# A change to a kernel

A Trainium2 kernel in raw Bass. Each change is traced through the code before it is run; then its result is given, and at the end why.

## The inputs

The reference program's inputs, by name, type and shape:

~~~text
x: float32 [2, 512, 256]
ctx_1024: float32 [2, 1024, 256]
mask_BxS2_if0: int32 [2, 1024]
g_xattn: float32 [4]
g_ffn: float32 [4]
L0_xattn_Wk: float32 [256, 256]
L0_xattn_bk: float32 [256]
L0_xattn_Wv: float32 [256, 256]
L0_xattn_bv: float32 [256]
L0_xattn_Wq: float32 [256, 256]
L0_xattn_bq: float32 [256]
L0_xattn_Woff: float32 [80, 256]
L0_xattn_boff: float32 [80]
L0_xattn_Wo: float32 [256, 256]
L0_xattn_bo: float32 [256]
L0_ffn_rhs: float32 [256, 256]
L1_xattn_Wq: float32 [16, 256, 8]
L1_xattn_Wk: float32 [16, 256, 8]
L1_xattn_Wv: float32 [16, 256, 8]
L1_xattn_Wo: float32 [128, 256]
L1_ffn_Wg: float32 [256, 8]
L1_ffn_bg: float32 [8]
L1_ffn_W1: float32 [8, 256, 1024]
L1_ffn_W2: float32 [8, 1024, 256]
L2_xattn_Wq: float32 [256, 256]
L2_xattn_bq: float32 [256]
L2_xattn_Wk: float32 [256, 256]
L2_xattn_bk: float32 [256]
L2_xattn_Wv: float32 [256, 256]
L2_xattn_bv: float32 [256]
L2_xattn_Wo: float32 [256, 256]
L2_xattn_bo: float32 [256]
L2_ffn_w1_w: float32 [1024, 256]
L2_ffn_w1_s: float32 [1024]
L2_ffn_w2_w: float32 [1024, 256]
L2_ffn_w2_s: float32 [1024]
L2_ffn_h1_w: float32 [1024, 1024]
L2_ffn_h1_s: float32 [1024]
L2_ffn_h2_w: float32 [1024, 1024]
L2_ffn_h2_s: float32 [1024]
L2_ffn_w3_w: float32 [256, 1024]
L2_ffn_w3_s: float32 [256]
L3_xattn_Wq: float32 [256, 32]
L3_xattn_bq: float32 [32]
L3_xattn_Wk: float32 [256, 32]
L3_xattn_bk: float32 [32]
L3_xattn_Wv: float32 [256, 32]
L3_xattn_bv: float32 [32]
L3_xattn_Wo: float32 [32, 256]
L3_xattn_bo: float32 [256]
L3_ffn_W_r: float32 [256, 256]
L3_ffn_W_k: float32 [256, 256]
L3_ffn_W_v: float32 [256, 256]
L3_ffn_mu_r: float32 [256]
L3_ffn_mu_k: float32 [256]
~~~

## The kernel

This version passes the check below. Parts that the changes do not touch are left out, as marked.

~~~python
from contextlib import ExitStack
import concourse.bass as bass
from concourse import mybir
F32 = mybir.dt.float32
BF16 = mybir.dt.bfloat16
F32R = mybir.dt.float32r
I32 = mybir.dt.int32
ALU = mybir.AluOpType
ACT = mybir.ActivationFunctionType
AX = mybir.AxisListType
P = 128
D = 256
DC = D // P
B = 2
S = 512
M = 1024
T = B * S
NT = T // P
QT = S // P
CT = B * M
NCT = CT // P
CH = 512
# ... lines 23 to 31 left out
ATT = {1: (16, 8, 256 ** -0.5), 2: (16, 16, 0.25), 3: (8, 4, 1.0 / float(32.0 ** 0.5))}
HG = 2
KT = M // P
PARTS = 2
# ... lines 36 to 41 left out
NGROUPS = {l: B * ATT[l][0] // HG for l in ATT}
GROUP0 = {l: sum(NGROUPS[i] for i in range(1, l)) for l in range(1, 5)}
EW = {l: ATT[l][0] * ATT[l][1] for l in ATT}
EC = {l: max(1, EW[l] // P) for l in ATT}
PREP0 = {l: sum(EC[i] * CT // CH for i in range(1, l)) for l in range(1, 5)}
QCH0 = {l: sum(EC[i] * T // CH for i in range(1, l)) for l in range(1, 5)}
GEN_STEPS = M // WIN - 1
GEN_LINKS = 10
def keys_and_queries(gi):
    firsts = sum(gi >= GROUP0[l] for l in ATT) if gi % KQ_BUFS == 0 else 0
    return 16 * (2 * HG * (gi // KQ_BUFS + 1) + HG * (PROD - 1) * firsts)
def cleared(l, g):
    return GROUP0[l] + l + (KQ_BUFS if l == 2 and g < KQ_BUFS else g + 1)
def contexts_read(l, g):
    return (GROUP0[l] + g) // 2 + 1 - (l - 1)
def chunk_rows(k):
    return chunk_of(k)[1]
def chunk_of(k):
    l = next(l for l in ATT if k < PREP0[l + 1])
    j = k - PREP0[l]
    return l, min(P, EW[l]), j // (CT // CH), j % (CT // CH)
LN_AT = {0: 0, 2: 1, 3: 2, 4: 3, 5: 4, 6: 5, 7: 6}
OUT_AT = {0: 0, 1: 1, 2: 2, 4: 3, 5: 4, 6: 5}
CTX_BANKS0 = {0: 0, 1: 2 * DC, 2: 2 * DC + 2 * EC[1], 3: 2 * DC + 2 * EC[1] + 2 * EC[2]}
HALVES = HG * QT * 2
LEAD = HALVES + 12
# ... lines 68 to 81 stand in the diff
CLEAR_SLOT = 1
CTX_SLOT = 4
XN0 = {s: s * NT for s in range(8)}
LATE_LOADS = 2 + 3 * 2 + 2 * 3
STORE_LAG = 3
PBUFS = 4
KCHUNKS = PREP0[4]
PREP_BANKS = (2, 3, 4, 5)
VW = sum(EW.values())
V0 = {l: sum(EW[i] for i in range(1, l)) for l in ATT}
RESTS = [0] * 6 + [1] * 3 + [2] * 6 + [1]
assert sum(RESTS) == KCHUNKS
KV_EARLY = (0, 1, 2, KT - 1)
LN0_BANKS = ((0, 1), (6, 7))
QT0_BANKS = ((6, 7), (0, 1))
FLAG_AT = QT
OUT0_BANKS = (6, 4)
QT_BANKS = (0, 1, 6, 7)
KV_FIRST = QT + 2
KV_SEQ = [b * KT + i for b in range(B) for i in (0, KT - 1, *range(1, QT + 1))] + [b * KT + i for b in range(B) for i in range(QT + 1, KT - 1)]
assert KCHUNKS == 2 * NT == NCT
def schedule(l):
    steps, turns, u, total = [], 0, 0, NGROUPS[l] * HALVES
    batch = NGROUPS[l] // B
    finish = {}
    for b in range(B - 1):
        first = NGROUPS[l] * KT - LEAD // HG + 1
        assert first > (b + 1) * batch * KT + CTX_SLOT
        for i, step in enumerate([("heads", (b, c)) for c in range(EC[l])] + [("out", (b, i)) for i in range(2)]):
# ... lines 111 to 114 left out
    def turn(kind, *what):
        nonlocal turns
        steps.append((kind, *what, turns))
        turns += 1
    def maxima(upto):
        nonlocal u
        while u < min(upto, total):
            turn("max", u)
            u += 1
            if u in LATE[l]:
                steps.append(LATE[l][u])
            if u % HALVES == 0:
                steps.append(("shift", u // HALVES - 1))
            if WARM_FROM <= u <= LEAD and u % HG == 0:
                steps.append(("warm",))
    def context(g):
        turn("context", g)
        steps.append(("normal", *steps[-1][1:]))
    for g in range(NGROUPS[l]):
        for kt in range(KT):
# ... lines 135 to 139 left out
            steps.append(("score", g, kt))
            maxima(LEAD + HG * sl)
            if sl % 2 and sl >= VALUES_LAG:
                steps.append(("values", (sl - VALUES_LAG) // KT, (sl - VALUES_LAG) % KT // 2))
            if kt == COPY_SLOT and g:
                steps.append(("copy", g - 1))
# ... lines 146 to 149 left out
            elif sl in finish:
                steps.append(finish[sl])
    steps += [("values", NGROUPS[l] - 1, m) for m in range((KT - VALUES_LAG + 1) // 2, KT // 2)] + [("copy", NGROUPS[l] - 1)]
    context(NGROUPS[l] - 1)
    steps.append(("tokens", 0))
# ... lines 155 to 158 left out
    return steps
# ... lines 160 to 168 left out
NF = F_GLU // P
# ... lines 170 to 173 left out
GLU_HALF = list(range(UP_CHUNKS + 2 * NF))
W3_FIRST = len(GLU_HALF)
GLU_ORDER = GLU_HALF[:-NF] + [W3_FIRST + i for i in range(W3_CHUNKS)] + GLU_HALF[-NF:] + GLU_HALF
# ... lines 177 to 186 left out
def glu_blocks(n):
    c = GLU_ORDER[n]
    return glu_half(n) * BLOCKS + ((c + 1) * UP_FS if c < UP_CHUNKS else NF + c + 1 - UP_CHUNKS)
def glu_buffer(n):
    return sum(c < W3_FIRST for c in GLU_ORDER[:n]) % 2
def build(nc, io):
    with ExitStack() as ctx:
# ... lines 194 to 201 left out
        kparts = {l: nc.dram_tensor(f"kparts{l}", [ATT[l][0] * ATT[l][1], PROD, CT], F32).ap() for l in ATT}
# ... lines 203 to 218 left out
        before = sb("before", [P, P], BF16)
# ... lines 220 to 235 left out
        class Region:
            def __init__(self, at=0):
                self.at = at
            def take(self, shape, dt=F32):
# ... lines 240 to 245 left out
                assert self.at <= ARENA, self.at
# ... lines 247 to 288 left out
        qp_mm, qp_hi, qp_lo = sem("qp_mm"), sem("qp_hi"), sem("qp_lo")
# ... lines 290 to 304 left out
        units_done, gathered = sem("units_done"), [sem(f"gathered{b}") for b in range(B)]
# ... lines 306 to 324 left out
        a_parts = [r.take([PARTS, CH], F32R) for _ in range(PBUFS)]
# ... lines 326 to 356 left out
        assert r3.at <= w0q_at
# ... lines 358 to 378 left out
        assert r.at <= KQ_AT - 2 * D
        TAIL_AT = ARENA - PARTS * CH
        QPH_AT = KQ_AT + (KQ_BUFS - 1) * M + KQ_BUFS * CH
        qph = [[Region(at + i * CH).take([CH], F32R) for i in range(PARTS)] for at in (TAIL_AT, QPH_AT)]
        after_att = QPH_AT + 2 * PARTS * CH
# ... lines 384 to 388 left out
        assert KQ_AT - 2 * D + E_MOE * 2 * D <= KQ_AT + (KQ_BUFS - 1) * M + CH
# ... lines 390 to 394 left out
        assert r.at <= KQ_AT - 2 * D
# ... lines 396 to 403 left out
        assert E_MOE == 2 ** 3
# ... lines 405 to 410 left out
        assert r.at <= TAIL_AT
        r = Region(GLU_WORDS)
        assert r.at >= after_att
# ... lines 414 to 418 left out
        assert r.at <= TAIL_AT
# ... lines 420 to 430 left out
        assert r.at <= KQ_AT
# ... lines 432 to 435 left out
        assert r.at <= end_l0
# ... lines 437 to 472 left out
        def glu_chunk_load(eng, n):
            eng.dma_start(g_raw[n % GLU_RAW], io["glu_w"][GLU_ORDER[n]]).then_inc(glu_raw[n % GLU_RAW], 16)
        @block.sync
        def _(sp):
# ... lines 477 to 497 left out
            def window(t, col, shift):
                b, i = t // QT, t % QT
                return bass.AP(tensor=kv_table.tensor, offset=kv_table.offset + (b * ROWS + i * P) * 2 * D + col * D + shift * WIN * 2 * D,
# ... lines 501 to 522 left out
            def general_windows(col, tiles):
                with sp.If(uncovered):
# ... lines 525 to 575 left out
            def first_queries(l):
                dh, k = ATT[l][1], QCH0[l]
                sp.wait_ge(kq_clear, cleared(l, 0))
                sp.wait_ge(qp_hi, k + 1)
                for h in range(HG):
                    for c in range(PARTS):
                        at = h * HALF_P + SHIFT_ROWS + c
                        sp.dma_start(Qc[0][at:at + PROD * (dh - 1) + 1:PROD].bitcast(F32), qph[k % 2][0][h * dh:(h + 1) * dh].bitcast(F32)).then_inc(kq_ld[0], 16)
            def queries_load(l, g):
# ... lines 585 to 589 left out
                k = QCH0[l] + b * EC[l] + g % (ATT[l][0] // HG) * HG * ATT[l][1] // P
                sp.wait_ge(qp_st[k % 2], 16 * PARTS * (k // 2 + 1))
# ... lines 592 to 598 left out
            def keys_stored(l):
                for i in range(PBUFS):
                    sp.wait_ge(prep_st[i], 16 * PARTS * (PREP0[l + 1] // PBUFS))
# ... lines 602 to 604 left out
            def attention_loads(l):
                ng = NGROUPS[l]
# ... lines 607 to 619 left out
            def moe_loads():
# ... lines 621 to 639 left out
                with sp.If(over):
# ... lines 641 to 651 left out
            def glu_loads():
                for n in range(GLU_RAW, len(GLU_ORDER)):
# ... lines 654 to 680 left out
        def _(pool):
# ... lines 682 to 732 left out
            def attention(l):
                shifts, contexts = GROUP0[l], 0
                for step in schedule(l):
                    if step[0] == "shift":
                        gi = GROUP0[l] + step[1]
                        pool.wait_ge(max_tr, gi + 1)
                        if gi >= 2:
                            pool.wait_ge(shift_ld[(gi - 2) % KQ_BUFS], 16 * SHIFT_ROWS * ((gi - 2) // KQ_BUFS + 1))
                        for r in range(P // SQ):
                            ch.link(pool.tensor_copy(mxq[0:HG * QT, r * SQ:(r + 1) * SQ], mxt[gi % 2][r * SQ:r * SQ + HG * QT, :]))
                        ch.link(pool.tensor_copy(shp[gi % 2][0][0:HG * QT], mxq[0:HG * QT]))
                        shifts = gi + 1
                        pool.tensor_tensor(shp[gi % 2][1][0:HG * QT], mxq[0:HG * QT], shp[gi % 2][0][0:HG * QT].bitcast(F32), ALU.subtract).then_inc(max_lo, 1)
                    elif step[0] == "score" and step[2] == CLEAR_SLOT and KQ_BUFS <= step[1] + 3 < NGROUPS[l]:
                        shift_rows(l, step[1] + 3, shifts, contexts)
                    elif step[0] == "normal" and step[1] < NGROUPS[l] - 1:
                        _, g, _ = step
                        n, dh = (GROUP0[l] + g) // 2, ATT[l][1]
                        b, h0 = g // (ATT[l][0] // HG), (g % (ATT[l][0] // HG) - 1) * HG
                        pool.wait_ge(ctx_read, contexts_read(l, g))
                        dst = xn[:, b * QT:(b + 1) * QT, h0 * dh:(h0 + 2 * HG) * dh].rearrange("p q (h e) -> p q h e", h=2 * HG)
                        sums = context_sums(l, n)
                        contexts = n + 1
                        ch.link(pool.tensor_tensor(rsum_p, sums[:, :, :, dh], bc(minus_one[:, 0:1].unsqueeze(2), [P, QT, 2 * HG]), ALU.pow))
                        pool.tensor_tensor(dst, sums[:, :, :, 0:dh], bc(rsum_p.unsqueeze(3), [P, QT, 2 * HG, dh]), ALU.mult).then_inc(norm_ready, 1)
                    elif step[0] == "variance":
                        inverse_deviation(2 * l + 1, [step[1]])
                        pool.wait_ge(rstd_ready, B * (2 * l + 1) + step[1] + 1)
# ... lines 761 to 764 left out
            for l in ATT:
                inverse_deviation(2 * l)
                attention(l)
# ... lines 768 to 775 left out
                if l == 1:
# ... lines 777 to 789 left out
                    for t in range(NT):
                        pool.indirect_dma_start(xn[:, t, :], None, slot_out, bass.IndirectOffsetOnAxis(slot_i[:, t:t + 1], 0)).then_inc(gathered[t // QT], 16)
        @block.scalar
        def _(act):
# ... lines 794 to 868 left out
            def store_parts(k):
                l, n, c, q = chunk_of(k)
                parts, rows = a_parts[k % PBUFS][0:n].bitcast(F32), kparts[l][c * P:c * P + n, :, q * CH:(q + 1) * CH]
                act.wait_ge(prepk_lo, k + 1)
                act.dma_start(rows[:, 0:PARTS], parts).then_inc(prep_st[k % PBUFS], 16)
                act.dma_start(rows[:, PARTS], parts[:, 0]).then_inc(prep_st[k % PBUFS], 16)
            def prepare(k):
# ... lines 876 to 879 left out
                if k >= PBUFS:
                    act.wait_ge(prep_st[k % PBUFS], 16 * PARTS * (k // PBUFS))
# ... lines 882 to 899 left out
            for i in range(PBUFS):
                act.wait_ge(prep_st[i], 16 * PARTS * (KCHUNKS // PBUFS))
# ... lines 902 to 913 left out
                act.activation(i8wT[:, i, :], bank[i][:, 0:D // 2].bitcast(BF16), ACT.Copy).then_inc(i8_qT, 1)
            act.wait_ge(i8_bc, 1)
            act.activation(i8sc_bc, bank[OUT0_BANKS[0]][:, 0:D], ACT.Copy).then_inc(i8_qT, 1)
            def i8_tokens_evac(b):
                for c in range(DC):
                    act.wait_ge(i8_tr, DC * (b + 1) + c + 1)
                    act.activation(i8xT[:, c, b * CH:(b + 1) * CH], bank[b * DC + c][:, 0:CH // 2].bitcast(BF16), ACT.Copy).then_inc(i8_qT, 1)
            def q_store(l, k, i):
                n, j = min(P, EW[l]), k - QCH0[l]
                q, c = j // EC[l], j % EC[l]
                act.wait_ge(qp_lo if i else qp_hi, k + 1)
                rows, copies = qparts[l][c * P:c * P + n, :, q * CH:(q + 1) * CH], 1 if i else PARTS
                act.dma_start(rows[:, PARTS:] if i else rows[:, 0:PARTS],
                              bc(qph[k % 2][i][0:n].bitcast(F32).unsqueeze(1), [n, copies, CH])).then_inc(qp_st[k % 2], 16)
            def first_rests(l):
                dh, k = ATT[l][1], QCH0[l]
                act.wait_ge(kq_clear, cleared(l, 0))
                act.wait_ge(qp_lo, k + 1)
# ... lines 932 to 938 stand in the diff
                if k >= 2:
                    act.wait_ge(qp_st[k % 2], 16 * PARTS * (k // 2))
                if l == 1:
                    ins = act.activation(qph[k % 2][0][0:n], bank[j][0:n], ACT.Copy)
# ... lines 943 to 949 stand in the diff
                if l == 2:
                    ln_evac(4, [0])
                    query_part(l, 0)
# ... lines 953 to 959 stand in the diff
                for step in schedule(l):
# ... lines 961 to 967 stand in the diff
                    elif step[0] == "normal" and step[1] < NGROUPS[l] - 1:
                        _, g, place = step
                        k = (GROUP0[l] + g) // 2
                        act.wait_ge(pv_tr, k + 1)
                        if k >= 2:
                            act.wait_ge(norm_ready, k - 1)
                        turned = bank[TURN_BANKS[place % 3]].rearrange("p (q h e) -> p q h e", q=QT, h=2 * HG)
                        act.activation(context_sums(l, k), turned[:, :, :, 0:dh + 1], ACT.Copy).then_inc(ctx_read, 1)
                    elif step[0] == "score":
                        _, g, kt = step
                        sl = (GROUP0[l] + g) * KT + kt
                        if sl >= PROBS:
                            act.wait_ge(pv_mm, (sl - PROBS) // 2 + 1)
                        act.wait_ge(st_mm, sl + 1)
                        act.activation(prob[sl % PROBS], st_bank[sl % 2][:], ACT.Exp, scale=scale).then_inc(exp_ready, 1)
                        if kt in WEIGHT_SLOTS and g >= WEIGHTS_AT:
                            i = (g - WEIGHTS_AT) * len(WEIGHT_SLOTS) + WEIGHT_SLOTS.index(kt)
                            if l == 1 and i < 4 * MOE_BUFS:
                                expert_part(act, i // 4, i % 4)
                            if l == 2 and i < 5 + GLU_RAW:
                                glu_first_load(act, i)
                    elif step[0] == "copy":
                        gi = GROUP0[l] + step[1]
                        act.wait_ge(pv_mm, KT // 2 * (gi + 1))
                        if gi >= 2:
                            act.wait_ge(pv_tr, gi // 2)
                        act.activation(pvs[gi % 2], bank[7][:, 0:D], ACT.Copy).then_inc(pv_evac, 1)
                    elif step[0] == "heads" and step[1][0] == B - 1:
                        _, (b, c), place = step
                        act.wait_ge(ctxT_mm, CTX_BANKS0[l] + b * EC[l] + c + 1)
                        act.activation(xnT[0:n, c, b * CH:(b + 1) * CH], bank[TURN_BANKS[place % 3]][0:n, :], ACT.Copy).then_inc(ctxT_ready, 1)
# ... lines 999 to 1006 stand in the diff
            act.activation(lge, lgs, ACT.Exp).then_inc(lg_exp, 1)
            act.wait_ge(prepv_mm, NCT + 1)
            for l in (2, 3):
                ins = act.activation(w[l]["bo"][:], bank[5][0:1, (l - 2) * D:(l - 1) * D], ACT.Copy)
            ins.then_inc(prepv_evac, 1)
            ups = FM // UP_PER_BANK
            def hidden(n, up, ready, down):
                for i in range(ups):
                    act.wait_ge(up, n * ups + i + 1)
                    if n >= 2 and i == 0:
                        act.wait_ge(down, n - 1)
                    act.activation(hid[n % 2][:, i * UP_PER_BANK:(i + 1) * UP_PER_BANK, :],
                                   bank[i % 4][:, 0:UP_PER_BANK * CAP].rearrange("p (f s) -> p f s", s=CAP), ACT.Relu).then_inc(ready, 1)
            def scan_loads(first, last):
                for n in range(first, min(last, GLU_CHUNKS)):
                    if n >= GLU_RAW:
                        act.wait_ge(scan_done, n - GLU_RAW + 1)
                    act.dma_start(scan_buf[n % GLU_RAW], io["glu_w"][n]).then_inc(glu_raw[n % GLU_RAW], 16)
# ... lines 1025 to 1030 left out
            with act.If(over):
                for j in range(OVER):
                    hidden(j, over_up, over_hid, over_down)
            attention(2)
# ... lines 1035 to 1050 left out
            query_part(3, 0)
# ... lines 1052 to 1058 left out
            attention(3)
# ... lines 1060 to 1068 left out
        def _(pe):
            def hold_clock(n, b):
                for _ in range(n):
                    pe.matmul(bank[b], identb[:], bc(identb[:].unsqueeze(1), [P, CH // P, P]), start=True, stop=True)
# ... lines 1073 to 1120 left out
            hold_clock(CTX_HOLD, 3)
# ... lines 1122 to 1193 left out
            ins.then_inc(i8_bc, 1)
            def i8_transposes(b):
                pe.wait_ge(i8_qT, DC)
                for t in range(b * QT, (b + 1) * QT):
                    pe.wait_ge(i8_xq, t + 1)
                    for c in range(DC):
                        ins = pe.transpose(bank[b * DC + c][:, 0:CH // 2].bitcast(BF16)[:, (t % QT) * P:(t % QT + 1) * P], i8xq[:, t, c * P:(c + 1) * P], identb[:])
                        if t % QT == QT - 1:
                            ins.then_inc(i8_tr, 1)
            def i8_products(b):
                pe.wait_ge(i8_qT, DC + 1 + (b + 1) * DC)
                pe.wait_ge(x_ready, QT * (b + 1))
                for t in range(b * QT, (b + 1) * QT):
                    for c in range(DC):
                        ins = pe.matmul(out0(t), i8xT[:, c, t * P:(t + 1) * P], i8wT[:, c, :], start=(c == 0), stop=(c == DC - 1))
                    if t % 2:
                        ins.then_inc(out_mm, 2)
            i8_transposes(0)
# ... lines 1212 to 1224 stand in the diff
                stage = 2 * l
                if l == 2:
                    ln_transposes(stage, [0])
                    for j in range(EC[l]):
                        query_product(l, j)
                    ln_transposes(stage, [1])
                    hold_clock(QUERY_HOLDS[l], 4)
                elif l == 1:
                    hold_clock(QUERY_HOLDS[l], 1)
                    pe.wait_ge(x_ready, stage * NT)
                order = schedule(l)
                rotation = [step for step in order if step[0] in ("max", "context", "heads", "out", "hold")]
                def bank_read(place):
                    step = rotation[place - len(TURN_BANKS)]
                    kind, what = step[0], step[1]
                    if kind == "hold":
                        return max_fin, GROUP0[l] + 1
                    if kind == "max":
# ... lines 1243 to 1247 left out
                    if what < NGROUPS[l] - 1:
# ... lines 1249 to 1266 left out
                def score(g, kt):
                    gi = GROUP0[l] + g
                    sl = gi * KT + kt
                    if sl == GROUP0[l] * KT:
                        pe.wait_ge(qp_lo, QCH0[l + 1])
# ... lines 1272 to 1294 left out
                def warm():
                    pe.wait_ge(pv_done, l)
                    pe.wait_ge(qp_lo, QCH0[l] + 1)
# ... lines 1298 to 1310 left out
                def turn_heads(which, place):
                    b, c = which
                    pe.wait_ge(norm_ready, (GROUP0[l] + (b + 1) * NGROUPS[l] // B) // 2)
# ... lines 1314 to 1328 left out
                        ins.then_inc(out_mm, 1)
                if l == 1:
                    pe.wait_ge(prepv_evac, NCT)
                for step in order:
                    if step[0] == "max":
                        row_max(*step[1:])
                    elif step[0] == "hold":
                        hold_bank(*step[1:])
                    elif step[0] == "warm":
                        warm()
                    elif step[0] == "score":
                        score(*step[1:])
                    elif step[0] == "values":
                        values(*step[1:])
                    elif step[0] == "context":
                        turn_context(*step[1:])
                    elif step[0] == "tokens":
                        ln_transposes(2 * l + 1, [step[1]])
# ... lines 1347 to 1353 stand in the diff
                        output(*step[1:])
            ln_transposes(2, [0])
            query_product(1, 0)
            i8_transposes(1)
            i8_products(1)
            attention(1)
            hold_clock(LN_HOLDS[3], 2)
            ln_transposes(3, [1])
            pe.wait_ge(xnT_ready, (LN_AT[3] + 1) * 4)
            pe.wait_ge(moe_small, 32)
            for t in range(NT):
                o = bank[6][:, t * E_MOE:(t + 1) * E_MOE]
                for i in range(DC):
                    ins = pe.matmul(o, xnT[:, i, t * P:(t + 1) * P], wg[:, i, :], start=(i == 0), stop=(i == DC - 1))
            ins.then_inc(lg_mm, 1)
            for l in (2, 3):
                o = bank[5][0:1, (l - 2) * D:(l - 1) * D]
                for c in range(EC[l]):
# ... lines 1372 to 1422 left out
            hold_clock(UNIT_HOLD, 2)
# ... lines 1424 to 1429 left out
                if e:
                    unit_turn_back(e - 1, unit_yT, unit_turn, unit_y)
                if e + 1 < E_MOE:
                    pe.wait_ge(unit_x[1], 16 * (E_MOE - 1))
                    unit_transposes(e + 1, unit_in[:, e + 1], unit_tr, unit_xT)
                unit_down_products(e, e % MOE_BUFS, unit_hid, unit_down, unit_yT)
            unit_turn_back(E_MOE - 1, unit_yT, unit_turn, unit_y)
            pe.wait_ge(over_ready, 1)
            over = pe.value_load(over_i[0:1, OVER:OVER + 1], min_val=0, max_val=1)
            with pe.If(over):
                pe.wait_ge(unit_y, E_MOE)
                for j in range(OVER):
                    pe.wait_ge(over_w, 48 * (j + 1))
                    unit_transposes(j, unit_in[:, 0], over_tr, over_xT)
                    unit_up_products(j, 0, over_up, over_hid, over_xT)
                    unit_down_products(j, 0, over_hid, over_down, over_yT)
                    unit_turn_back(j, over_yT, over_turn, over_y)
            pe.wait_ge(sum_ready, 4)
# ... lines 1448 to 1453 stand in the diff
            pe.wait_ge(xnT_ready, (LN_AT[5] + 1) * 4)
            def gated_unit(low_weights):
                def split_products(out, weights, tokens, weights_stay, first, last):
                    pairs = [(0, 0), (0, 1)] + [(1, 0)] * low_weights
                    for i, (a, b) in enumerate(pairs):
                        stationary, moving = (weights[a], tokens[b]) if weights_stay else (tokens[b], weights[a])
                        ins = pe.matmul(out, stationary, moving, start=(first and i == 0), stop=(last and i == len(pairs) - 1))
                    return ins
                for n, c in enumerate(GLU_ORDER):
                    if c >= W3_FIRST:
                        continue
                    h = glu_half(n)
                    pe.wait_ge(glu_split, n + 1)
                    wbuf = g_w[glu_buffer(n)]
                    if c < UP_CHUNKS:
                        pe.wait_ge(tokens_split, (h + 1) * DC)
                        for i in range(UP_FS):
                            f = c * UP_FS + i
# ... lines 1472 to 1480 left out
                    else:
# ... lines 1482 to 1492 left out
                        if (h, layer, f) == (1, 2, NF - 1):
                            query_product(3, 0)
                    if c == len(GLU_HALF) - 1:
                        if h == 0:
                            pe.wait_ge(glu_split, GLU_ORDER.index(W3_FIRST + W3_CHUNKS - 1) + 1)
# ... lines 1498 to 1506 left out
            low, no_low = (pe.value_load(low_flags[0:1, i:i + 1], min_val=0, max_val=1) for i in range(2))
            with pe.If(no_low):
                gated_unit(False)
            with pe.If(low):
                gated_unit(True)
            attention(3)
            hold_clock(LN_HOLDS[7], 2)
            ln_transposes(7, [1])
            hold_clock(MIX_HOLD, 4)
# ... lines 1516 to 1538 left out
        def _(dve):
# ... lines 1540 to 1552 left out
            def normalise_batch(stage, b):
                dve.wait_ge(var_ready, B * stage + b + 1)
                dve.wait_ge(rstd_ready, B * stage + b + 1)
                for t in range(b * QT, (b + 1) * QT):
                    dve.tensor_scalar(xn[:, t, :], x[:, t, :], mv[:, t, 0:1], rstd[:, t:t + 1], ALU.subtract, ALU.mult).then_inc(xn_ready, 1)
            def normalise(stage, first=0):
# ... lines 1559 to 1567 left out
                for b in range(first, B):
                    normalise_batch(stage, b)
# ... lines 1570 to 1585 left out
            normalise_batch(0, 0)
# ... lines 1587 to 1595 left out
            normalise_batch(0, 1)
# ... lines 1597 to 1648 left out
            def rest(k):
                l, n, c, q = chunk_of(k)
                dve.wait_ge(prepk_hi, k + 1)
                src, (hi, lo) = bank[PREP_BANKS[k % 4]][0:n, :], (a_parts[k % PBUFS][0:n, i] for i in range(PARTS))
# ... lines 1653 to 1658 left out
            def general(col, tiles, use):
# ... lines 1660 to 1663 left out
                for t in tiles:
# ... lines 1665 to 1670 left out
                    with dve.Fori(1, M // WIN) as s:
# ... lines 1672 to 1684 left out
                        assert done[0] == GEN_LINKS, done
# ... lines 1686 to 1782 left out
            links = ch.n
            with dve.If(all_covered):
# ... lines 1785 to 1787 left out
            ch.n = links
            with dve.If(some_uncovered):
# ... lines 1790 to 1793 left out
            assert ch.n == links_covered
# ... lines 1795 to 1836 left out
            normalise_batch(1, 0)
# ... lines 1838 to 1840 left out
            normalise_batch(1, 1)
            normalise_batch(2, 0)
            quantise(1)
            def split_queries(l, first, last):
                n = min(P, EW[l])
                for j in range(first, last):
                    k = QCH0[l] + j
                    dve.wait_ge(qp_hi, k + 1)
                    hi, lo = (v[0:n] for v in qph[k % 2])
                    if l == 1:
                        ins = dve.tensor_tensor(lo, bank[j][0:n], hi.bitcast(F32), ALU.subtract)
                    else:
                        ins = dve.scalar_tensor_tensor(lo, bank[j][0:n], w[l]["bq"][:, j % EC[l]:j % EC[l] + 1], hi.bitcast(F32), ALU.add, ALU.subtract)
                    ins.then_inc(qp_lo, 1)
            split_queries(1, 0, 1)
            add_i8(1)
            def clear_sums():
                dve.memset(bank[7], 0.0).then_inc(pv_done, 1)
# ... lines 1859 to 1873 stand in the diff
                    gi = GROUP0[l] + g
                    dve.wait_ge(max_mm, un + 1)
                    if uu % HALVES == 0 and gi >= 2:
                        dve.wait_ge(max_fin, gi - 1)
                    dve.tensor_reduce(mxh[gi % 2][:, col, hf:hf + 1], bank[TURN_BANKS[place % 3]], AX.X, ALU.max).then_inc(max_red, 1)
                    if uu % HALVES == HALVES - 1:
                        dve.wait_ge(max_red, un + 1)
                        if gi >= 2:
                            dve.wait_ge(max_tr, gi - 1)
                        dve.tensor_reduce(mxg[gi % 2][:, 0:HG * QT], mxh[gi % 2], AX.X, ALU.max).then_inc(max_fin, 1)
                def turn_max(g):
                    gi = GROUP0[l] + g
                    dve.wait_ge(max_fin, gi + 1)
                    if gi >= 2:
                        dve.wait_ge(max_lo, gi - 1)
                    dve.transpose(mxt[gi % 2], mxg[gi % 2]).then_inc(max_tr, 1)
                def normalise_context(g, place):
                    gi = GROUP0[l] + g
                    b, h0 = g // (H // HG), (g % (H // HG) - 1) * HG
                    dve.wait_ge(pv_tr, gi // 2 + 1)
                    turned = bank[TURN_BANKS[place % 3]].rearrange("p (q h e) -> p q h e", q=QT, h=2 * HG)
                    if gi >= 2:
                        dve.wait_ge(norm_ready, gi // 2)
# ... lines 1897 to 1903 stand in the diff
                        normalise_batch(2 * l, 1)
                    elif step[0] == "max":
                        reduce_half(*step[1:])
                    elif step[0] == "shift":
                        turn_max(step[1])
                    elif step[0] == "heads" and step[1][0] < B - 1:
                        _, (b, c), place = step
                        dve.wait_ge(ctxT_mm, CTX_BANKS0[l] + b * EC[l] + c + 1)
                        dve.tensor_copy(xnT[0:n, c, b * CH:(b + 1) * CH], bank[TURN_BANKS[place % 3]][0:n, :]).then_inc(ctxT_ready, 1)
                    elif step[0] == "normal" and step[1] == NGROUPS[l] - 1:
                        normalise_context(*step[1:])
                    elif step[0] == "out":
                        _, (b, i), place = step
                        t = b * QT + 2 * i
                        dve.wait_ge(out_mm, OUT_AT[2 * l] * NT + t + 2)
                        dve.scalar_tensor_tensor(x[:, t:t + 2, :], bank[TURN_BANKS[place % 3]].rearrange("p (j d) -> p j d", j=2), tgx[:, l:l + 1],
                                                 x[:, t:t + 2, :], ALU.mult, ALU.add).then_inc(x_ready, 2)
                        for k in range(t - i, t + 1):
                            statistics(2 * l + 1, k)
                    elif step[0] == "variance":
                        tile_statistics(2 * l + 1, (step[1] + 1) * QT - 1)
# ... lines 1925 to 1931 stand in the diff
            dve.wait_ge(moe_small, 32)
            ch.link(dve.tensor_tensor(lgs, lg, bc(bg.unsqueeze(1), [P, NT, E_MOE]), ALU.add))
            ch.link(dve.tensor_reduce(lgm, lgs, AX.X, ALU.max))
            dve.tensor_tensor(lgs, lgs, bc(lgm, [P, NT, E_MOE]), ALU.subtract).then_inc(lg_exp_in, 1)
            for e in range(E_MOE):
                dve.memset(unit_base[:, e:e + 1], float(CAP * e))
                dve.memset(first_best[:, e:e + 1], float(E_MOE - e))
            for k in range(OVER):
                dve.memset(limits[:, k], (k + 1) * CAP + 0.5)
            for i in range(3):
                ins = dve.memset(sums[i][:, 0:E_MOE], 0.0)
            ch.link(ins)
            dve.wait_ge(lg_exp, 1)
            ch.link(dve.tensor_reduce(lgz, lge, AX.X, ALU.add))
            ch.link(dve.reciprocal(lgz, lgz))
            ch.link(dve.tensor_tensor(lge, lge, bc(lgz, [P, NT, E_MOE]), ALU.mult))
            ch.link(dve.tensor_reduce(lgm, lge, AX.X, ALU.max))
            ch.link(dve.tensor_tensor(lgs, lge, bc(lgm, [P, NT, E_MOE]), ALU.is_ge))
# ... lines 1950 to 2023 left out
            with dve.If(over):
# ... lines 2025 to 2027 left out
                    copy_in(j, over_tr, over_xT, over_up)
                    copy_returned(j, over_down, over_yT, over_turn)
                    if j:
                        dve.wait_ge(over_st, 16 * j)
                    copy_out(j, unit_out[0], over_turn, over_y)
            dve.wait_ge(scan_done, GLU_CHUNKS)
            ch.link(dve.tensor_scalar(scan_bits, scan_bits, BF16_REST, None, ALU.bitwise_and))
            dve.tensor_reduce(low_sum, scan_bits, AX.X, ALU.max).then_inc(sum_ready, 1)
            dve.wait_ge(sum_mm, 3)
            dve.tensor_scalar(low_flags[:, 0:1], bank[6][0:1, 0:1], 0.5, None, ALU.is_gt).then_inc(flag_ready, 1)
            dve.tensor_scalar(low_flags[:, 1:2], bank[6][0:1, 0:1], 0.5, None, ALU.is_lt).then_inc(flag_ready, 1)
            clear_sums()
            for t in range(NT):
                dve.wait_ge(gathered[t // QT], 16 * QT)
                dve.scalar_tensor_tensor(x[:, t, :], xn[:, t, :], gate_tok[:, t:t + 1], x[:, t, :], ALU.mult, ALU.add).then_inc(x_ready, 1)
                if t % QT:
                    tile_statistics(4, t - 1)
                if t % QT == QT - 1:
# ... lines 2046 to 2052 stand in the diff
            def split_tokens(h):
                dve.wait_ge(xnT_ready, LN_AT[5] * 4 + 2 * (h + 1))
                cols = slice(h * CH, (h + 1) * CH)
                for c in range(DC):
                    split(xnT[:, c, cols], *(v[:, c, cols] for v in g_x)).then_inc(tokens_split, 1)
            def split_weights(n, low_weights):
                c = GLU_ORDER[n]
                dve.wait_ge(glu_raw[n % GLU_RAW], 16 * raw_loads(n))
                if c >= W3_FIRST:
                    rows3 = slice((c - W3_FIRST) * NF // W3_CHUNKS, (c - W3_FIRST + 1) * NF // W3_CHUNKS)
                    hi, lo = (v[:, rows3].rearrange("p f d -> p (f d)") for v in g_w3)
                else:
                    hi, lo = (v[:] for v in g_w[glu_buffer(n)])
                    before = [i for i in range(n) if GLU_ORDER[i] < W3_FIRST]
                    if len(before) >= 2:
                        dve.wait_ge(glu_mm, glu_blocks(before[-2]))
                if low_weights:
                    split(g_raw[n % GLU_RAW], hi, lo).then_inc(glu_split, 1)
# ... lines 2071 to 2081 left out
            def gated_unit(low_weights):
                split_weights(0, low_weights)
                split_weights(1, low_weights)
                normalise(5, first=1)
                split_tokens(0)
                split_tokens(1)
                dve.wait_ge(glu_ld, 16 * 5)
                a = 0
                for n, c in enumerate(GLU_ORDER):
                    if c < W3_FIRST:
                        for _ in range(UP_FS if c < UP_CHUNKS else 1):
                            layer, f = a // NF % 3, a % NF
                            if a == BLOCKS + 2 * NF:
                                normalise_batch(6, 0)
                            dve.wait_ge(glu_act, a + 1)
                            if layer == 0:
                                if a >= 2:
                                    dve.wait_ge(act_split, a - 1)
                                ch.link(dve.scalar_tensor_tensor(g_tmp[a % 2], bank[2 + f % 2], gsc[:, 1, f:f + 1], g_silu[a % 2], ALU.mult, ALU.mult))
                            if layer == 0:
                                dve.tensor_copy(g_a[0][0][:, f, :], g_tmp[a % 2]).then_inc(gated_high, 1)
                            else:
                                split(g_tmp[a % 2], *(v[:, f, :] for v in g_a[layer % 2])).then_inc(act_split, 1)
                            a += 1
                    if n + 2 < len(GLU_ORDER):
                        split_weights(n + 2, low_weights)
                    if c == len(GLU_HALF) - 1:
                        if glu_half(n):
                            split_queries(3, 0, 1)
# ... lines 2111 to 2125 stand in the diff
            dve.wait_ge(xnT_ready, (LN_AT[7] + 1) * 4)
            for i, dst in ((1, xk), (0, xr)):
                for b in range(B):
                    lo, hi = b * S, (b + 1) * S
                    for c in range(DC):
                        ch.link(dve.tensor_scalar(dst[:, c, lo:hi], xnT[:, c, lo:hi], mmu[:, i, c:c + 1], None, ALU.mult))
                        dve.scalar_tensor_tensor(dst[:, c, lo + 1:hi], xnT[:, c, lo:hi - 1], mom[:, i, c:c + 1], dst[:, c, lo + 1:hi],
                                                 ALU.mult, ALU.add).then_inc(mix_ready, 1)
            for i in range(B * DC):
                h, c = i // DC, i % DC
                dve.wait_ge(rk_act, i + 1)
                ka = kact[:, c, h * CH:(h + 1) * CH]
                dve.tensor_tensor(ka, ka, ka, ALU.mult).then_inc(rk_sq, 1)
            for t in range(NT):
                dve.wait_ge(fv_mm, t + 1)
                dve.wait_ge(rk_act, B * DC + t + 1)
                ch2 = dve.tensor_tensor(rv[:, t, :], rv[:, t, :], bank[4 + t % 2][:, 0:D], ALU.mult)
                ch2.then_inc(rv_ready, 1)
# ... lines 2144 to 2185 left out
~~~

## The check

Each version is built for the chip and then run in the instruction-level simulator with its race detector on. The run must end, and the outputs must be finite and agree with the reference within bounds. A version can fail by a data race, a semaphore race, a deadlock, NaN or inf, wrong values, a read of memory that it has not written, or a refusal by the build. The simulator fills memory that was never written with NaN and refuses most reads of bytes that still belong to an earlier tile. The race detector takes semaphore waits and drains, with what follows from them, as order. Queue order serves between TensorE's matmuls and transposes, except in the row-tile case below; on another engine it does not order a compute instruction's write after an earlier compute instruction's read, whatever the distance. It also counts as data races, when nothing orders them, two engines on one PSUM bank and 32-partition quadrant, reads included; two matmuls from different row tiles of one tiling mode into one bank and quadrant; and two Pool instructions in which different Q7 cores both read or both write the same 16 partitions, the cores being counted from each operand's start partition. A wait on an engine's compute instruction covers its earlier compute instructions. Most reads of SBUF or PSUM bytes last written under another tensor's name are refused, padding included.

## Change 1, to the kernel above

~~~diff
--- before.py
+++ after.py
@@ -68,14 +68,15 @@
 VALUES_LAG = 3
 TAIL_HOLDS = 2
 WARM_FROM, LEAD_HOLDS = 2, 4
-LATE = {l: {4: ("late norm",), 9: ("late tokens",), 13: ("late query", 1), 17: ("late split",)} for l in (1, 3)}
-LATE[2] = {5: ("late query", 2), 10: ("late query", 3), 15: ("late split",)}
+LATE = {l: {4: ("late norm",), 9: ("late tokens",), 13: ("late query", 1, 0), 15: ("late query", 1, 1), 18: ("late split",)} for l in (1, 3)}
+LATE[2] = {3: ("late query", 2, 0), 5: ("late query", 2, 1), 7: ("late query", 3, 0), 9: ("late query", 3, 1), 12: ("late split",)}
 LATE_QUERY = {1: 1, 2: 2, 3: 1}
 TURN_BANKS = (4, 5, 6)
 NORMAL_LAG = 4
 WEIGHTS_AT = 4
 WEIGHT_SLOTS = (2, 6)
-LN_HOLDS = {3: 8, 4: 52, 5: 22, 7: 16}
+LN_HOLDS = {3: 8, 4: 10, 5: 22, 7: 16}
+GATHER_HOLDS, GATHERED_HOLDS = 5, 20
 QUERY_HOLDS = {1: 10, 2: 4}
 CTX_HOLD, UNIT_HOLD, MIX_HOLD = 14, 44, 22
 COPY_SLOT = 1
@@ -932,7 +933,8 @@
                 for h in range(HG):
                     at = h * HALF_P + SHIFT_ROWS + PARTS
                     act.dma_start(Qc[0][at:at + PROD * (dh - 1) + 1:PROD].bitcast(F32), qph[k % 2][1][h * dh:(h + 1) * dh].bitcast(F32)).then_inc(kq_ld[0], 16)
-                q_store(l, k, 1)
+                for i in range(PARTS):
+                    q_store(l, k, i)
             def query_part(l, j):
                 n, k = min(P, EW[l]), QCH0[l] + j
                 act.wait_ge(qp_mm, k + 1)
@@ -943,7 +945,6 @@
                 else:
                     ins = act.activation(qph[k % 2][0][0:n], bank[j][0:n], ACT.Identity, bias=w[l]["bq"][:, j % EC[l]:j % EC[l] + 1])
                 ins.then_inc(qp_hi, 1)
-                q_store(l, k, 0)
             def attention(l):
                 H, dh, scale = ATT[l]
                 n = min(P, EW[l])
@@ -953,7 +954,8 @@
                     first_rests(l)
                     query_part(l, 1)
                     ln_evac(4, [1])
-                    q_store(l, QCH0[l] + 1, 1)
+                    for i in range(PARTS):
+                        q_store(l, QCH0[l] + 1, i)
                     act.wait_ge(kq_ld[0], keys_and_queries(GROUP0[l]))
                 else:
                     act.activation(exp_ready_table[:], onesf[0:1, 0:1], ACT.Exp)
@@ -961,7 +963,9 @@
                     if step[0] == "late tokens":
                         ln_evac(2 * l, [1])
                     elif step[0] == "late query":
-                        query_part(l, step[1])
+                        if step[2] == DC - 1:
+                            query_part(l, step[1])
+                            q_store(l, QCH0[l] + step[1], 0)
                     elif step[0] == "late split":
                         for j in range(LATE_QUERY[l], QCH0[l + 1] - QCH0[l]):
                             q_store(l, QCH0[l] + j, 1)
@@ -999,8 +1003,8 @@
             i8_tokens_evac(0)
             ln_evac(2, [0])
             query_part(1, 0)
+            i8_tokens_evac(1)
             first_rests(1)
-            i8_tokens_evac(1)
             attention(1)
             ln_evac(3)
             act.wait_ge(lg_exp_in, 1)
@@ -1212,13 +1216,14 @@
             i8_products(0)
             def ln_transposes(stage, batches=range(B)):
                 transposes(xn, xnT_mm, 0, D, xn_ready, XN0[stage], batches)
-            def query_product(l, j):
+            def query_product(l, j, parts=range(DC)):
                 n, k = min(P, EW[l]), QCH0[l] + j
                 q, c = j // EC[l], j % EC[l]
                 pe.wait_ge(xnT_ready, LN_AT[2 * l] * 4 + 2 * (q + 1))
-                for i in range(DC):
+                for i in parts:
                     ins = pe.matmul(bank[j][0:n, :], w[l]["q"][:, i, c * P:c * P + n], xnT[:, i, q * CH:(q + 1) * CH], start=(i == 0), stop=(i == DC - 1))
-                ins.then_inc(qp_mm, 1)
+                    if i == DC - 1:
+                        ins.then_inc(qp_mm, 1)
             def attention(l):
                 H, dh, _ = ATT[l]
                 n = min(P, EW[l])
@@ -1347,7 +1352,7 @@
                     elif step[0] == "late tokens":
                         ln_transposes(2 * l, [1])
                     elif step[0] == "late query":
-                        query_product(l, *step[1:])
+                        query_product(l, step[1], step[2:])
                     elif step[0] == "heads":
                         turn_heads(*step[1:])
                     elif step[0] == "out":
@@ -1448,6 +1453,9 @@
             pe.matmul(bank[6][0:1, 0:1], onesf[:, 0:1], low_sum, start=True, stop=True).then_inc(sum_mm, 1)
             pe.wait_ge(flag_ready, 3)
             hold_clock(LN_HOLDS[4], 2)
+            for n in range(1, QT + 1):
+                pe.wait_ge(gathered[0], 16 * n)
+                hold_clock(GATHER_HOLDS if n < QT else GATHERED_HOLDS, 2)
             attention(2)
             hold_clock(LN_HOLDS[5], 2)
             ln_transposes(5, [1])
@@ -1859,15 +1867,13 @@
                 for i in range(2):
                     ins = dve.memset(mxg[i][:, HG * QT:], 0.0)
                 ch.link(ins)
-            def attention(l):
+            def second_queries():
+                split_queries(2, 0, 1)
+                normalise_batch(4, 1)
+                split_queries(2, 1, 2)
+            def attention(l, steps):
                 H, dh, _ = ATT[l]
                 n = min(P, EW[l])
-                if l == 2:
-                    split_queries(l, 0, 1)
-                    normalise_batch(4, 1)
-                    split_queries(l, 1, 2)
-                else:
-                    clear_sums()
                 def reduce_half(uu, place):
                     g, col, hf = uu // HALVES, uu % HG * QT + uu // (2 * HG) % QT, uu // HG % 2
                     un = GROUP0[l] * HALVES + uu
@@ -1897,7 +1903,7 @@
                     ch.link(dve.reciprocal(rsum, turned[:, :, :, dh]))
                     dst = xn[:, b * QT:(b + 1) * QT, h0 * dh:(h0 + 2 * HG) * dh].rearrange("p q (h e) -> p q h e", h=2 * HG)
                     dve.tensor_tensor(dst, turned[:, :, :, 0:dh], bc(rsum.unsqueeze(3), [P, QT, 2 * HG, dh]), ALU.mult).then_inc(norm_ready, 1)
-                for step in schedule(l):
+                for step in steps:
                     if step[0] == "late split":
                         split_queries(l, LATE_QUERY[l], QCH0[l + 1] - QCH0[l])
                     elif step[0] == "late norm":
@@ -1925,7 +1931,8 @@
                     elif step[0] == "normalise":
                         normalise_batch(2 * l + 1, step[1])
             dve.wait_ge(prepv_evac, NCT)
-            attention(1)
+            clear_sums()
+            attention(1, schedule(1))
             normalise(3, first=1)
             dve.wait_ge(lg_mm, 1)
             lg = bank[6][:, 0:NT * E_MOE].rearrange("p (t e) -> p t e", t=NT)
@@ -2046,7 +2053,10 @@
                     tile_statistics(4, t)
                 if t == QT - 1:
                     normalise_batch(4, 0)
-            attention(2)
+            second_queries()
+            second = schedule(2)
+            all_maxima = second.index(("shift", NGROUPS[2] - 1)) + 1
+            attention(2, second[:all_maxima])
             def split(src, hi, lo):
                 ch.link(dve.tensor_copy(hi, src))
                 return dve.tensor_tensor(lo, src, hi.bitcast(F32), ALU.subtract)
@@ -2111,15 +2121,19 @@
                         add_glu(glu_half(n))
             links = ch.n
             low, no_low = (dve.value_load(low_flags[0:1, i:i + 1], min_val=0, max_val=1) for i in range(2))
+            with dve.If(low):
+                attention(2, second[all_maxima:])
+                gated_unit(True)
+            links_low = ch.n
+            ch.n = links
             with dve.If(no_low):
+                attention(2, second[all_maxima:])
                 gated_unit(False)
                 dve.sem_inc(chain_dve, len(GLU_ORDER))
-            links_without = ch.n
-            ch.n = links
-            with dve.If(low):
-                gated_unit(True)
-            assert ch.n == links_without + len(GLU_ORDER)
-            attention(3)
+            ch.n += len(GLU_ORDER)
+            assert ch.n == links_low
+            clear_sums()
+            attention(3, schedule(3))
             normalise(7, first=1)
             dve.wait_ge(fin_ld, 16 * 5)
             ch.link(dve.tensor_scalar(mom, mmu, -1.0, 1.0, ALU.mult, ALU.add))
~~~

### Trace

1. The diff, in order.
- `LATE`: each late query becomes two steps, one per contraction chunk, at u = 13/15 for l = 1 and 3, and 3/5 and 7/9 for l = 2. Splits move to 18 and 12.
- `LN_HOLDS[4]` falls from 52 to 10; `GATHER_HOLDS` and `GATHERED_HOLDS` are new.
- `first_rests` stores both parts to `qparts` (`qp_st`); `query_part` no longer stores; the l = 2 prologue and the late query step store explicitly.
- `i8_tokens_evac(1)` moves before `first_rests(1)` (banks 2 and 3, `i8_qT`).
- `query_product` takes `parts` and increments `qp_mm` only on the last.
- PE gains four waits on `gathered[0]` with holds in bank 2.
- DVE `attention` takes its steps; `second_queries` and `clear_sums` come out of it; the rest of attention(2) moves into both `If` branches.

2. Do the `qp_st` counts still reach their waits? QCH0 is 0, 2, 6, 8.
- k = 0: `first_rests(1)` issues i = 0 and 1, so `qp_st[0]` = 32.
- k = 1: late query stores 0, late split stores 1, so `qp_st[1]` = 32.
- k = 2: `first_rests(2)`; k = 3: the prologue loop; k = 4 and 5: late steps; k = 7: late steps.
- k = 6 needs a `first_rests(3)`, whose call lies in left-out lines; attention's printed else branch has none.

The wait `16 * PARTS * (k // 2)` before k = 4 is 64, which is k = 0 and k = 2 complete. No store for k = 4 is issued before that wait.

3. Can k = 4 overwrite `qph[0]` while `first_queries(2)` still copies it into `Qc`? ACT executes `act.wait_ge(kq_ld[0], keys_and_queries(GROUP0[l]))` before any schedule step, and both first-load paths increment `kq_ld[0]`. That line closes it. The hi store now follows `act.wait_ge(qp_lo, k + 1)`, and its own `q_store` also waits on `qp_hi`, so the source is written.

4. Does moving `i8_tokens_evac(1)` make a cycle? It needs `i8_tr`, from PE's `i8_transposes(1)`, which follows `query_product(1, 0)` and waits for `i8_xq`. DVE runs `quantise(1)` before `split_queries(1, 0, 1)`, so nothing there needs `first_rests(1)`. Banks 2 and 3 are apart from bank 0, which DVE reads after `qp_hi`. No cycle in the printed lines.

5. The split query product. `step[2:]` is `(0,)` and then `(1,)`, DC = 2. Part 0 has `start=True` and no increment; part 1 has `stop=True` and increments `qp_mm`. ACT acts only when `step[2] == DC - 1`, once per query. Between them come row maxima in banks 4, 5, 6, and for l = 2 a warm at u = 4 between 3 and 5 (l = 1: u = 14). If the warm wrote the query's bank with `start`, it would clear the has_written bits; its output line is left out. Its wait on `pv_done`, raised by `dve.memset(bank[7], 0.0)`, points to bank 7. The open group in bank 1, 2 or 3 has no printed intruder.

6. Late split at u = 12 for l = 2. DVE needs `qp_hi` = 6, hence PE's step at u = 9. PE reaches turn 9 with reductions of earlier turns only (three turn banks), and DVE has passed 12. No deadlock. The l = 1 split at 18 is likewise after part 1 at 15 and below LEAD = 16 + 12 = 28.

7. DVE branches. `second.index(("shift", NGROUPS[2] - 1))`: NGROUPS[2] = 2·16/2 = 16, total = 256, and u = 256 is a multiple of 16, so `("shift", 15)` exists. Chain count: the low branch ends at links + A + G(True); the other starts again from links, adds A + G(False), then `len(GLU_ORDER)` by `sem_inc` and by `ch.n +=`. This is the same difference as the old assertion, with A on both sides. `low_flags` is loaded earlier than before, but `dve.wait_ge(max_red, un + 1)` in `reduce_half` waits on a later DVE instruction and covers the flag writes.

8. `clear_sums` is called before attention(1), before the gather adds, and before attention(3): `pv_done` = 1, 2, 3, matching `pe.wait_ge(pv_done, l)`. The third call follows DVE's whole attention(2), as it did inside attention(3).

9. The new PE loop:
`for n in range(1, QT + 1): pe.wait_ge(gathered[0], 16 * n)`, so waits at 16, 32, 48, 64.
The producer is `for t in range(NT): pool.indirect_dma_start(...).then_inc(gathered[t // QT], 16)`, with no wait between iterations. Four DMAs, t = 0..3, are in flight together on one semaphore. Which increments meet the wait at 16?

10. The Trainium skill's DMA page says that each of the 16 engines posts its own +1, that nothing orders DMAs across the engines, and that an intermediate count with two DMAs in flight on one semaphore does not identify a finished one. So 16 may come from t = 0 whole, or from a mix of t = 0..3. The waits at 32 and 48 are equally ambiguous. Only 64, the total, has one meaning.

11. Is it closed by the one issuing queue? Issue order on a queue does not say which of several DMAs in flight on one semaphore a partial count stands for. Is it harmless because PE only holds its clock? No gathered data is read by those holds: `hold_clock` reads `identb` and writes bank 2, as the preceding hold did. The values are unaffected. The check, however, counts a wait that different increments can meet as a fault in itself, without asking for a data access. DVE's own use, `dve.wait_ge(gathered[t // QT], 16 * QT)`, waits only for the total of 64, so it is free of this; the new waits for 16, 32 and 48 are not. No line before or inside the loop orders the four increments.

12. Could the loop hang? The gathers are issued independently of attention(2), and the semaphore reaches 64. It ends.

13. Weighing: query stores, chunked products, branch counts and clears close on printed lines, with the warm's bank and the call of `first_rests(3)` unseen. The partial waits on `gathered[0]` hold on every schedule, since four unordered DMAs always share the semaphore. The forecast is a semaphore race at the first of these waits. The remaining doubt is whether the detector takes the gathers of one Pool queue as ordered.

Verdict before the run: it fails with a semaphore race (chance of passing: 27 in 100).

### Result

The version failed with a semaphore race.

~~~text
SemaphoreRace: PE (I-7178) waits for semaphore $208 gathered0 >= 16, which can be met by Pool (I-1671) (incremented it to 16) and also by Pool (I-1680) (incremented it to 64): on hardware the wait may pass after either.
~~~

## Trying a fix

Steps 9 to 11 found it: PE's wait for gathered0 >= 16 can be met by Pool I-1671 or I-1680. A repair needs separate counts; new semaphores were refused, so tiles 1 to 3 reuse prep_st[1] to prep_st[3], at rest at 128 after ACT's printed waits.

~~~diff
--- before.py
+++ after.py
@@ -472,4 +472,5 @@
             else:
                 glu_chunk_load(eng, i - 5)
+        gather_done = [(gathered[0], 16)] + [(prep_st[t], 16 * PARTS * (KCHUNKS // PBUFS) + 16) for t in range(1, QT)] + [(gathered[1], 16 * QT)] * QT
         def glu_chunk_load(eng, n):
             eng.dma_start(g_raw[n % GLU_RAW], io["glu_w"][GLU_ORDER[n]]).then_inc(glu_raw[n % GLU_RAW], 16)
@@ -790,5 +791,5 @@
                     pool.wait_ge(units_done, 1)
                     for t in range(NT):
-                        pool.indirect_dma_start(xn[:, t, :], None, slot_out, bass.IndirectOffsetOnAxis(slot_i[:, t:t + 1], 0)).then_inc(gathered[t // QT], 16)
+                        pool.indirect_dma_start(xn[:, t, :], None, slot_out, bass.IndirectOffsetOnAxis(slot_i[:, t:t + 1], 0)).then_inc(gather_done[t][0], 16)
         @block.scalar
         def _(act):
@@ -1455,5 +1456,5 @@
             hold_clock(LN_HOLDS[4], 2)
             for n in range(1, QT + 1):
-                pe.wait_ge(gathered[0], 16 * n)
+                pe.wait_ge(*gather_done[n - 1])
                 hold_clock(GATHER_HOLDS if n < QT else GATHERED_HOLDS, 2)
             attention(2)
@@ -2046,5 +2047,5 @@
             clear_sums()
             for t in range(NT):
-                dve.wait_ge(gathered[t // QT], 16 * QT)
+                dve.wait_ge(*gather_done[t])
                 dve.scalar_tensor_tensor(x[:, t, :], xn[:, t, :], gate_tok[:, t:t + 1], x[:, t, :], ALU.mult, ALU.add).then_inc(x_ready, 1)
                 if t % QT:
~~~

Each of the first four gathers is now the only increment that can complete its count: 16 on gathered[0], 144 on prep_st[1] to prep_st[3]. ACT waits for 128 on those before attention(1), and the gathers follow its later results, so the older waits for at most 128 stay safe. Risks are a left-out use of these semaphores, mixing ACT and Pool DMAs on one semaphore, and a fault hidden behind this race. Passing is somewhat likelier than not. Chance of passing: 68 in 100.

The patched version stopped with an error in the simulator.

~~~text
RuntimeError: Attempt to update semaphore #156 prep_st1 in software dma but it must start at 0 and instead its value is 128
~~~

### A second try, on top of the first

The first try's cause stands, but its patch fell short: a software DMA may update a semaphore only if it starts at 0, and prep_st1 (#156) stands at 128, from 8 stores of ACT at 16 each. The run stopped there, so it clears nothing later. The build had also refused three more semaphores. The line that set the fault off is still PE's wait at 16, 32 and 48 while four Pool gathers share gathered[0]. This repair orders those increments with gathered[0] and gathered[1] alone. Even tiles take gathered[0] and odd tiles gathered[1], and Pool waits for gather t - 2 before it issues gather t. Each increment then follows those that an earlier wait counted. Waiting after every gather would also do, but this keeps two in flight. Both totals stay 64.

~~~diff
--- before.py
+++ after.py
@@ -472,5 +472,5 @@
             else:
                 glu_chunk_load(eng, i - 5)
-        gather_done = [(gathered[0], 16)] + [(prep_st[t], 16 * PARTS * (KCHUNKS // PBUFS) + 16) for t in range(1, QT)] + [(gathered[1], 16 * QT)] * QT
+        gather_done = [(gathered[t % 2], 16 * (t // 2 + 1)) for t in range(NT)]
         def glu_chunk_load(eng, n):
             eng.dma_start(g_raw[n % GLU_RAW], io["glu_w"][GLU_ORDER[n]]).then_inc(glu_raw[n % GLU_RAW], 16)
@@ -791,4 +791,6 @@
                     pool.wait_ge(units_done, 1)
                     for t in range(NT):
+                        if t >= 2:
+                            pool.wait_ge(*gather_done[t - 2])
                         pool.indirect_dma_start(xn[:, t, :], None, slot_out, bass.IndirectOffsetOnAxis(slot_i[:, t:t + 1], 0)).then_inc(gather_done[t][0], 16)
         @block.scalar
~~~

Gather t adds to its semaphore only after Pool has seen gather t - 2 complete there, so the count that PE or DVE awaits for a tile can be completed by that tile's gather alone. No semaphore is added, and both are again used by gathers alone and start at 0. Pool waits only for DMAs it has issued, so no cycle arises. The remaining risk is a fault behind the race, chiefly in attention(2) split across the branches. Chance of passing: 80 in 100.

The patched version passed the check.

The run confirms that gathers two apart, ordered by Pool's waits, remove the race; it was not run on a chip. The patch cures the fault and keeps the paced holds, but gives up having more than two gathers in flight. The waits before t = 6 and 7 serve only DVE's new per-tile waits; totals for DVE's last tiles would spare them. "only if it starts at 0" is too strong: gather 2 raises `gathered[0]` from 16. The first try's "A repair needs separate counts" is too strong as well: DMAs that waits order may share one semaphore, as gathers 0 and 2 do here.

## Why change 1 failed

The deciding rule stands in the message. The Trainium skill's DMA page agrees: with two DMAs in flight on one semaphore, an intermediate count does not say which has landed. Before the change the printed waits asked only for the total, `16 * QT`.

On a chip the partial waits guard only `hold_clock`, which reads `identb` and writes bank 2. An early pass shifts the holds in time and touches no gathered data, so by the code only the checker objects (not run).

The trace in hindsight. The forecast was right, by the real cause; steps 9 and 10 decided it and hold. The remaining doubt of step 13, whether the detector takes the gathers of one Pool queue as ordered, is settled: it does not. The patched version keeps the split query product, the moved stores and evacuation, and the doubled DVE branches; its pass settles for the check the doubts in steps 5 and 2, which rested on left-out lines for the warm's output bank and for the call of `first_rests(3)`. Step 11's view that no value depends on the partial waits stands on the code of change 1 (not run). In the patched version DVE waits on partial counts too, and there they guard the data that it reads.

To carry over. Where a change adds a wait on a semaphore that several DMAs in flight raise, check that it asks for their total, or that waits order the DMAs: a partial count can otherwise be met by different DMAs, even when the wait only paces an engine.
